# A change to a kernel

A Trainium2 kernel in Tile for eight cores. Each change is traced through the code before it is run; then its result is given, and at the end why.

## The inputs

From the reference program:

~~~python
kernel_name = 'mk_adj_ffn_d1_adj_256_b664ec'
~~~

The reference program's inputs, by name, type and shape, before any split over the cores:

~~~text
x: bfloat16 [3327, 256]
adj: bfloat16 [3327, 3327]
L0_gnn_W: bfloat16 [256, 256]
L0_gnn_We: bfloat16 [8, 1]
L0_gnn_be: bfloat16 [8]
L0_gnn_a_src: bfloat16 [8, 32]
L0_gnn_a_dst: bfloat16 [8, 32]
L0_gnn_Wr: bfloat16 [256, 256]
L0_gnn_br: bfloat16 [256]
L0_ffn_ln1_w: bfloat16 [256]
L0_ffn_ln2_w: bfloat16 [256]
L0_ffn_wq: bfloat16 [256, 256]
L0_ffn_wk: bfloat16 [128, 256]
L0_ffn_wv: bfloat16 [128, 256]
L0_ffn_wo: bfloat16 [256, 256]
L0_ffn_router_w: bfloat16 [8, 256]
L0_ffn_w1: bfloat16 [8, 682, 256]
L0_ffn_w2: bfloat16 [8, 256, 682]
L0_ffn_w3: bfloat16 [8, 682, 256]
~~~

## The kernel

This version passes the check below. Parts that the changes do not touch are left out, as marked.

~~~python
import numpy as np
from concourse import mybir, bass
import concourse.tile as tile
F32, F16, BF16 = mybir.dt.float32, mybir.dt.float16, mybir.dt.bfloat16
U16, U32 = mybir.dt.uint16, mybir.dt.uint32
ALU = mybir.AluOpType
ACT = mybir.ActivationFunctionType
AX = mybir.AxisListType
N, NPAD, M, P, T, C = 3327, 3328, 416, 104, 4, 256
KS = 6
K1 = KS + 1
NV = 24
HID = 682
NKT = 26
GROUPS = [list(range(8))]
HCH = [(j * 128, min(128, HID - j * 128)) for j in range(6)]
WPK = 2 * HID * 2 + 6 * C
def input_shard_spec():
    e = ("core_a", "core_b", "hbm")
    return {"L0_ffn_w1": (e, None, None), "L0_ffn_w2": (e, None, None), "L0_ffn_w3": (e, None, None)}
def _rope_const():
    inv = 1.0 / 10000.0 ** (np.arange(0, 64, 2, dtype=np.float32) / 64)
# ... lines 23 to 33 left out
    return out
def _mask_const():
    r = np.arange(8)[:, None, None]
    u = np.arange(16)[None, :, None]
    v = np.arange(16)[None, None, :]
    out = np.zeros((8, 128, 16), np.float32)
    for c in range(8):
        out[c] = np.where(8 * u + r <= 8 * v + c, 0.0, -1e30).reshape(128, 16)
    return out
def kernel(tc, ins, outs):
# ... lines 44 to 48 left out
    V, S, G, PE, SY = nc.vector, nc.scalar, nc.gpsimd, nc.tensor, nc.sync
# ... lines 50 to 66 left out
    with ExitStack() as st:
        pc = st.enter_context(tc.tile_pool(name="const", bufs=1))
        pd = st.enter_context(tc.tile_pool(name="dramp", bufs=1, space=bass.MemoryType.DRAM))
        def ct(name, shape, dt):
            return pc.tile(shape, dt, name=name)
        xt = ct("xt", [P, T, C], BF16)
# ... lines 73 to 76 left out
        wn = ct("n_L0_gnn_W", [128, 2, C], BF16)
        S.dma_start(out=wn[:], in_=ins["L0_gnn_W"][:, :].rearrange("(a p) c -> p a c", p=128))
        cp = ct("cp", [128, 128 + 128 + 2 * NV + 16], F32)
        S.dma_start(out=cp[:], in_=cpack_d[:, :])
        ident = cp[:, 0:128]
        ltri = cp[0:P, 128:256]
        iotav = cp[0:P, 256:256 + 2 * NV].rearrange("p (a v) -> p a v", a=2)
        hsel = cp[:, 256 + 2 * NV:].rearrange("p (a h) -> p a h", a=2)
        asd = ct("asd", [128, 2, 2], BF16)
        S.dma_start(out=asd[:, 0, :], in_=ins["L0_gnn_a_dst"][:, :].flatten().rearrange("(a p) -> p a", p=128))
        S.dma_start(out=asd[:, 1, :], in_=ins["L0_gnn_a_src"][:, :].flatten().rearrange("(a p) -> p a", p=128))
        idb = ct("idb", [128, 128], BF16)
        V.tensor_copy(idb[:], ident)
        S.preload_act_table_set("natural_log_exp_and_others")
        eps5 = ct("eps5", [128, 1], F32)
# ... lines 92 to 100 left out
        x1 = ct("x1", [P, T, C], F32)
# ... lines 102 to 118 left out
        with ExitStack() as sa:
            pa = sa.enter_context(tc.tile_pool(name="pa", bufs=1))
            pk = sa.enter_context(tc.tile_pool(name="pk", bufs=2))
            pp = sa.enter_context(tc.tile_pool(name="ppA", bufs=1, space=bass.MemoryType.PSUM))
            adv = adj[0:3320, :].rearrange("(m r) c -> r m c", r=8)
            adt = [pa.tile([P, NPAD], BF16, name="adt%d" % t, tag="adt", bufs=3) for t in range(T)]
            for t in range(T):
                V.memset(adt[t][:, N:NPAD], 0.0)
            def load_adj(t):
                if t < 3:
                    SY.dma_start(out=adt[t][:, 0:N], in_=adv[bass.ds(pid, 1), t * P:(t + 1) * P, :].rearrange("o p c -> (o p) c"))
                else:
                    SY.dma_start(out=adt[t][0:103, 0:N], in_=adv[bass.ds(pid, 1), 312:415, :].rearrange("o p c -> (o p) c"))
                    SY.dma_start(out=adt[t][103:104, 0:N], in_=adj[bass.ds(lastr, 1), :])
            dmask = pa.tile([P, 8 * P], BF16, name="dmask")
            SY.dma_start(out=dmask[:], in_=dmask_d[bass.ds(pid, 1), :, :].rearrange("o p j -> (o p) j"))
            load_adj(0)
            dgb = pa.tile([P, T], BF16, name="dgb")
# ... lines 137 to 147 left out
            load_adj(3)
            def load_w(name, rows):
                t = ct("n_" + name, [128, rows // 128, C], BF16)
                SY.dma_start(out=t[:], in_=ins[name][:, :].rearrange("(a p) c -> p a c", p=128))
                return t
# ... lines 153 to 182 left out
            keys = [pa.tile([P, NPAD], U32, name="key%d" % i) for i in range(2)]
            for i in range(2):
                kv16 = keys[i][:].bitcast(U16).rearrange("p (j two) -> p j two", two=2)
                G.iota(kv16[:, :, 0].rearrange("p (m r) -> p m r", r=8), pattern=[[1, M], [M, 8]], base=0, channel_multiplier=0,
                       allow_small_or_imprecise_dtypes=True)
            def transpose_to(dst_fn, src, nchunk, rows=128):
                for a in range(nchunk):
                    for ck in range(2):
                        ps = pp.tile([128, 128], BF16, name="ptr", tag="ptr", bufs=2)
                        PE.transpose(ps[:, 0:rows], src[0:rows, a, ck * 128:(ck + 1) * 128], idb[0:rows, 0:rows])
                        dst_fn(ps, ck, a)
            WT = pa.tile([128, 2, 256], BF16, name="WT")
            WrT = pa.tile([128, 2, 256], BF16, name="WrT")
            def perm_dst(dst):
                def f(ps, ck, a):
                    S.copy(dst[:, ck, :].rearrange("p (d h) -> p h d", h=8)[:, a * 4:(a + 1) * 4, :],
                           ps[:].rearrange("p (h d) -> p h d", d=32))
                return f
            def plain_dst(dst):
                def f(ps, ck, a):
                    S.copy(dst[:, ck, a * 128:(a + 1) * 128], ps[:])
                return f
            def dup_transpose(dst, rot, src, nch):
                nh = 2 * nch
                for ck in range(2):
                    ps = pp.tile([128, 2, 128], BF16, name="pdup", tag="ptr", bufs=2)
                    for a in range(nch):
                        PE.transpose(ps[:, a, :], src[:, a, ck * 128:(ck + 1) * 128], idb[:])
                    flat = ps[:, 0:nch, :].rearrange("p a f -> p (a f)")
                    S.copy(dst[:, ck, :, :, :], flat.rearrange("p (h d) -> p h d", h=nh).unsqueeze(2).to_broadcast([128, nh, 2, 64]))
                    pv = flat.rearrange("p (h two d) -> p h two d", two=2, d=32)
                    for hf in range(2):
                        (S.copy if hf else V.tensor_copy)(
                            rot[:, ck, :, :, hf * 32:hf * 32 + 32], pv[:, :, 1 - hf, :].unsqueeze(2).to_broadcast([128, nh, 2, 32]))
            transpose_to(perm_dst(WT), wn, 2)
            ablk = pa.tile([128, 2, 16], BF16, name="ablk")
            for a in range(2):
                for k in range(2):
                    V.tensor_scalar(ablk[:, a, k * 8:(k + 1) * 8], hsel[:, a, :], asd[:, k, a:a + 1], None, ALU.mult)
            wsd = pa.tile([128, 2, 16], F16, name="wsd")
            for ck in range(2):
                ps = pp.tile([128, 16], F32, name="pwsd", tag="ptr", bufs=2)
                for a in range(2):
                    PE.matmul(ps[:], lhsT=wn[:, a, ck * 128:(ck + 1) * 128], rhs=ablk[:, a, :], start=(a == 0), stop=(a == 1))
                V.tensor_copy(wsd[:, ck, :], ps[:])
            def rsqrt_act(dst, src, eps, tmp):
                S.activation(tmp, src, ACT.Ln, bias=eps)
                S.activation(dst, tmp, ACT.Exp, scale=-0.5)
            xnT = pa.tile([128, 2, 2, M], F16, name="xnT")
            htab = nc.dram_tensor("htab", [NPAD, 272], U16)
            hrow = pa.tile([P, T, 272], U16, name="hrow")
            pay = pa.tile([P, T, 3, 21], F32, name="pay")
            G.memset(pay[:, :, 1:3, 12:13], 0.0)
            Gts = [pa.tile([128, 2, K1, 272], U16, name="Gt%d" % i) for i in range(2)]
            for i in range(2):
                G.memset(Gts[i][96:128, :, KS, :], 0)
            mv = pa.tile([P, T, 2], F32, name="mv")
            rs = pa.tile([P, T], F32, name="rs")
            for t in range(T):
                bs = pk.tile([P, 6], F32, name="bs")
                V.bn_stats(bs[:], xt[:, t, :])
                V.bn_aggr(mv[:, t, :], bs[:])
            lt = pa.tile([P, T], F32, name="lt")
            rsqrt_act(rs[:], mv[:, :, 1], eps5[0:P, :], lt[:])
            for t in range(T):
                xn = pk.tile([P, C], F32, name="xn")
                V.tensor_scalar(xn[:], xt[:, t, :], mv[:, t, 0:1], rs[:, t:t + 1], ALU.subtract, ALU.mult)
                ps = pp.tile([128, 2, P], F32, name="pxn", tag="pxn")
                for ck in range(2):
                    PE.transpose(ps[:, ck, :], xn[:, ck * 128:(ck + 1) * 128], ident[0:P, 0:P])
                hi = xnT[:, 0, :, t * P:(t + 1) * P]
                S.copy(hi, ps[:])
                V.tensor_tensor(xnT[:, 1, :, t * P:(t + 1) * P], ps[:], hi, ALU.subtract)
            def xn_matmul(ps, rhs, t, start, stop):
                for i, (hl, ck) in enumerate(((0, 0), (0, 1), (1, 0), (1, 1))):
                    PE.matmul(ps, lhsT=xnT[:, hl, ck, t * P:(t + 1) * P], rhs=rhs[:, ck, :], start=start and i == 0, stop=stop and i == 3)
            for t in range(T):
                ph = pp.tile([P, 272], F32, name="ph", tag="ph")
                xn_matmul(ph[:, 0:256], WT, t, True, True)
                xn_matmul(ph[:, 256:272], wsd, t, True, True)
                S.copy(hrow[:, t, 0:256].bitcast(F16), ph[:, 0:256])
                S.copy(Gts[t // 2][0:P, t % 2, KS, 0:256].bitcast(F16), ph[:, 0:256])
                V.tensor_copy(hrow[:, t, 256:272].bitcast(F32), ph[:, 256:264])
                G.tensor_copy(Gts[t // 2][0:P, t % 2, KS, 256:272], hrow[:, t, 256:272])
                V.tensor_tensor(pay[:, t, :, 13:21], ph[:, 264:272].unsqueeze(1).to_broadcast([P, 3, 8]),
                                beb[0:P, :].unsqueeze(1).to_broadcast([P, 3, 8]), ALU.add)
            with tc.collective(replica_groups=GROUPS, shared_outs=[htab[:, :]], sems=1) as cc:
                inc = cc.remote_dma_broadcast_einops(
                    htab[:, :].rearrange("(r t p) c -> p r t c", r=8, t=T), hrow[:], remote_sem=cc.sems[0],
                    repeat="R p t c -> S p R t c")
                cc.wait_inc(cc.sems[0], inc, acquire=[htab[:, :]])
            G.memset(vaug[:].bitcast(U32), 0x3C003C00)
            sel = pa.tile([P, T, 3, 128], F32, name="sel")
            G.memset(sel[:, :, 1:3, 0:P], 0.0)
            G.memset(sel[:, :, 0, P:128], 0.0)
            G.tensor_copy(sel[:, :, 0, 0:P], ident[0:P, 0:P].unsqueeze(1).to_broadcast([P, T, P]))
            NSEG = 8
            SEG = NPAD // NSEG
            B3 = [128, K1, 8]
            selT = pa.tile([128, T, 3, P], F32, name="selT")
            zb = pa.tile([128, T, K1, 8], F32, name="zb")
            nov = pa.tile([P, T, 2], F32, name="nov")
            def weights_a():
                transpose_to(perm_dst(WrT), wrn, 2)
                dup_transpose(wqT, wqR, wqn, 2)
                dup_transpose(wkT, wkR, wkn, 1)
            def weights_b():
                transpose_to(plain_dst(wvT), wvn, 1)
                transpose_to(plain_dst(woT), won, 2)
                for ck in range(2):
                    ps = pp.tile([128, 8], BF16, name="prw", tag="ptr", bufs=2)
                    PE.transpose(ps[:], rwn[:, ck * 128:(ck + 1) * 128], idb[0:8, 0:8])
                    V.tensor_copy(rwT[:, ck, :], ps[:])
                brp = pa.tile([1, 256], BF16, name="brp")
                V.tensor_copy(brp[:].rearrange("p (d h) -> p h d", h=8), brn[:].rearrange("p (h d) -> p h d", d=32))
                brp_[0] = brp
            def expert_in(wi, w, pp):
                dst = wpk[:, wi * 2 * HID:(wi + 1) * 2 * HID].rearrange("p (k f) -> p k f", k=2)
                for ck in range(2):
                    for jj in range(0, 6, 3):
                        ps = pp.tile([128, 3, 128], BF16, name="pwt", tag="pv", bufs=2)
                        tot = 0
                        for j in range(jj, jj + 3):
                            o, n = HCH[j]
                            PE.transpose(ps[:, j - jj, 0:n], w[0:n, j, ck * 128:(ck + 1) * 128], idb[0:n, 0:n])
                            tot += n
                        S.copy(dst[:, ck, jj * 128:jj * 128 + tot], ps[:].rearrange("p a b -> p (a b)")[:, 0:tot])
            def weights_c(pp):
                dst = wpk[:, 4 * HID:].rearrange("p (j c) -> p j c", c=C)
                for j in range(6):
                    o, n = HCH[j]
                    ps = pp.tile([128, 256], BF16, name="pw2", tag="pv", bufs=2)
                    for a in range(2):
                        PE.transpose(ps[0:n, a * 128:(a + 1) * 128], w2[:, a, o:o + n], idb[:])
                    S.copy(dst[0:n, j, :], ps[0:n, :])
            brp_ = [None]
            G.memset(wpk[:, 2 * HID * 2:], 0.0)
            for t in range(T):
                key = keys[t % 2]
                win = adt[t][:, 8 * P * t:8 * P * (t + 1)]
                (V if t < 2 else G).tensor_tensor(win, win, dmask[:], ALU.mult)
                S.copy(key[:].bitcast(BF16).rearrange("p (j two) -> p j two", two=2)[:, :, 1], adt[t][:])
                cand = pk.tile([P, NSEG * 8], F32, name="cand")
                kf = key[:].bitcast(F32)
                for s in range(NSEG):
                    V.max(cand[:, s * 8:(s + 1) * 8], kf[:, s * SEG:(s + 1) * SEG])
                top = pk.tile([P, 3, 8], F32, name="top")
                cand2 = pk.tile([P, NSEG * 8], F32, name="cand2")
                V.max(top[:, 0, :], cand[:])
                V.match_replace(cand2[:], top[:, 0, :], cand[:], -1e30)
                V.max(top[:, 1, :], cand2[:])
                V.match_replace(cand2[:], top[:, 1, :], cand2[:], -1e30)
                V.max(top[:, 2, :], cand2[:])
                tf = top[:].rearrange("p a b -> p (a b)")[:, 0:3 * KS]
                V.tensor_copy(pay[:, t, :, 0:KS], tf.bitcast(U16).rearrange("p (s k two) -> p s k two", two=2, k=KS)[:, :, :, 0])
                V.tensor_scalar(pay[:, t, :, KS:2 * KS], tf.bitcast(BF16).rearrange("p (s k two) -> p s k two", two=2, k=KS)[:, :, :, 1],
                                0.0, None, ALU.max)
                G.tensor_copy(pay[:, t, 0, 12:13], dgb[:, t:t + 1])
                ov = pk.tile([P, 2], F32, name="ov")
                V.tensor_scalar(ov[:], pay[:, t, 1:3, KS], 0.0, None, ALU.is_gt)
                V.tensor_scalar(nov[:, t, :], ov[:], -1.0, 1e30, ALU.add, ALU.mult)
                ppos = pp.tile([P, 1], F32, name="ppos", tag="psm", bufs=2)
                for i in range(2):
                    PE.matmul(ppos[:], lhsT=ltri[:, 0:P], rhs=ov[:, i:i + 1], start=(i == 0), stop=(i == 1))
                pos = pk.tile([P, 1], F32, name="pos")
                V.tensor_copy(pos[:], ppos[:])
                for i in range(2):
                    V.tensor_scalar(sel[:, t, 1 + i, P:128], iotav[:, i, :], pos[:], ov[:, i:i + 1], ALU.is_equal, ALU.mult)
                pv = pp.tile([128, 21], F32, name="pv", tag="psm", bufs=2)
                for i in range(3):
                    PE.matmul(pv[:], lhsT=sel[:, t, i, :], rhs=pay[:, t, i, :], start=(i == 0), stop=(i == 2))
                idx = pk.tile([128, KS], U32, name="idx", bufs=T)
                V.tensor_copy(idx[:], pv[:, 0:KS])
                vv = pk.tile([128, K1 + 8], F32, name="vv")
                V.tensor_copy(vv[:], pv[:, KS:21])
                for k in range(KS):
                    G.indirect_dma_start(out=Gts[t // 2][:, t % 2, k, :], out_offset=None, in_=htab[:, :],
                                         in_offset=bass.IndirectOffsetOnAxis(ap=idx[:, k:k + 1], axis=0))
                pst = pp.tile([128, 3, P], F32, name="pst", tag="pst")
                for i in range(3):
                    PE.matmul(pst[:, 0, :], lhsT=sel[:, t, i, :], rhs=ident[0:P, 0:P], start=(i == 0), stop=(i == 2))
                for i in range(2):
                    PE.matmul(pst[:, 1 + i, :], lhsT=sel[:, t, 1 + i, :], rhs=ident[0:P, 0:P], start=True, stop=True)
                S.copy(selT[:, t, :, :], pst[:])
                bias = pk.tile([128, K1], F32, name="bias")
                V.tensor_scalar(bias[:], vv[:, 0:K1], 0.0, -1e30, ALU.is_le, ALU.mult)
                z = zb[:, t, :, :]
                V.tensor_tensor(z, vv[:, 0:K1].unsqueeze(2).to_broadcast(B3), web[:].unsqueeze(1).to_broadcast(B3), ALU.mult)
                V.tensor_tensor(z, z, vv[:, K1:K1 + 8].unsqueeze(1).to_broadcast(B3), ALU.add)
                V.tensor_tensor(z, z, bias[:].unsqueeze(2).to_broadcast(B3), ALU.add)
                if t == 0:
                    weights_a()
                elif t == 1:
                    weights_b()
                    for u in range(T):
                        px = pp.tile([P, 256], F32, name="px", tag="ph")
                        PE.matmul(px[:], lhsT=idb[0:P, 0:P], rhs=xt[:, u, :].rearrange("p (h d) -> p d h", h=8), start=True, stop=False)
                        xn_matmul(px[:], WrT, u, False, False)
                        PE.matmul(px[:], lhsT=ones_r[:, 0:P], rhs=brp_[0][:], start=False, stop=True)
                        S.copy(x1[:, u, :].rearrange("p (h d) -> p d h", h=8), px[:].rearrange("p (d h) -> p d h", h=8))
            Gws, dns = {}, {}
            def combine_a(q):
                Gt = Gts[q]
                ts_ = slice(2 * q, 2 * q + 2)
                B4 = [128, 2, K1, 8]
                z2 = pk.tile(B4, F32, name="z2")
                zf = z2[:].rearrange("p t k h -> p (t k h)")
                V.tensor_tensor(z2[:], zb[:, ts_, :, :], Gt[:, :, :, 256:272].bitcast(F32), ALU.add)
                V.scalar_tensor_tensor(zf, zf, 0.2, zf, ALU.mult, ALU.max)
                zm = pk.tile([128, 2, 8], F32, name="zm")
                V.tensor_reduce(zm[:], z2[:].rearrange("p t k h -> p t h k"), AX.X, ALU.max)
                pmr = pp.tile([P, 2, 2, 8], F32, name="pmr", tag="psm", bufs=2)
                for i in range(2):
                    for u in range(2):
                        PE.matmul(pmr[:, i, u, :], lhsT=selT[:, 2 * q + u, 1 + i, :], rhs=zm[:, u, :], start=True, stop=True)
                mt = pk.tile([P, 3, 2, 8], F32, name="mt")
                V.tensor_tensor(mt[:, 0:2, :, :], pmr[:], nov[:, ts_, :].rearrange("p t i -> p i t").unsqueeze(3).to_broadcast([P, 2, 2, 8]), ALU.add)
                V.tensor_tensor(mt[:, 2, :, :], mt[:, 0, :, :], mt[:, 1, :, :], ALU.max)
                V.tensor_tensor(mt[:, 2, :, :], mt[:, 2, :, :], zm[0:P, :, :], ALU.max)
                pmt = pp.tile([128, 2, 8], F32, name="pmt", tag="psm", bufs=2)
                for u in range(2):
                    for i in range(3):
                        PE.matmul(pmt[:, u, :], lhsT=sel[:, 2 * q + u, i, :], rhs=mt[:, 2, u, :], start=(i == 0), stop=(i == 2))
                V.tensor_tensor(z2[:], z2[:], pmt[:].unsqueeze(2).to_broadcast(B4), ALU.subtract)
                S.activation(z2[:], z2[:], ACT.Exp)
                dn = pk.tile([128, 2, 8], F32, name="dn")
                for u in range(2):
                    Gw = pk.tile([128, K1, 256], F32, name="Gw")
                    V.tensor_tensor(Gw[:].rearrange("p k (d h) -> p k d h", h=8),
                                    Gt[:, u, :, 0:256].bitcast(F16).rearrange("p k (d h) -> p k d h", h=8),
                                    z2[:, u, :, :].unsqueeze(2).to_broadcast([128, K1, 32, 8]), ALU.mult)
                    if u == 0:
                        V.tensor_reduce(dn[:], z2[:].rearrange("p t k h -> p t h k"), AX.X, ALU.add)
                    Gws[2 * q + u], dns[2 * q + u] = Gw, dn
            def combine_b(t):
                Gw, dn = Gws[t], dns[t]
                pn = pp.tile([P, 264], F32, name="pn", tag="pn")
                for k in range(K1):
                    PE.matmul(pn[:, 0:256], lhsT=selT[:, t, 0, :], rhs=Gw[:, k, :], start=(k == 0), stop=(k == KS))
                PE.matmul(pn[:, 256:264], lhsT=selT[:, t, 0, :], rhs=dn[:, t % 2, :], start=True, stop=True)
                rdn = pk.tile([P, 8], F32, name="rdn")
                V.reciprocal(rdn[:], pn[:, 256:264])
                xg = pk.tile([P, 256], F32, name="xg")
                V.tensor_tensor(xg[:].rearrange("p (d h) -> p d h", h=8), pn[:, 0:256].rearrange("p (d h) -> p d h", h=8),
                                rdn[:].unsqueeze(1).to_broadcast([P, 32, 8]), ALU.mult)
                x1v = x1[:, t, :].rearrange("p (h d) -> p d h", h=8)
                V.tensor_tensor(x1v, xg[:].rearrange("p (d h) -> p d h", h=8), x1v, ALU.add)
                bs = pk.tile([P, 6], F32, name="bs2")
                V.bn_stats(bs[:], x1[:, t, :])
                m2 = pk.tile([P, 2], F32, name="m2")
                V.bn_aggr(m2[:], bs[:])
                sc = pk.tile([P, 6], F32, name="sc")
                rsqrt_act(sc[:, 0:1], m2[:, 1:2], eps5[0:P, :], sc[:, 1:2])
                V.tensor_scalar(sc[:, 4:5], m2[:, 0:1], sc[:, 0:1], -1.0, ALU.mult, ALU.mult)
                S.activation(y[:, t, :], x1[:, t, :], ACT.Identity, bias=sc[:, 4:5], scale=sc[:, 0:1])
                V.tensor_scalar(sc[:, 2:3], m2[:, 1:2], sc[:, 0:1], sc[:, 0:1], ALU.mult, ALU.mult)
                rsqrt_act(sc[:, 3:4], sc[:, 2:3], eps6[0:P, :], sc[:, 5:6])
                hh = pk.tile([P, C], F32, name="hh")
                S.activation(hh[:], y[:, t, :], ACT.Copy, scale=sc[:, 3:4])
                ps = pp.tile([128, 2, P], F32, name="phh", tag="pxn")
                for ck in range(2):
                    PE.transpose(ps[:, ck, :], hh[:, ck * 128:(ck + 1) * 128], ident[0:P, 0:P])
                for ck in range(2):
                    hi = hhT[:, ck, t * P:(t + 1) * P]
                    S.activation(hi, ps[:, ck, :], ACT.Copy, scale=lnwf[:, 0, ck:ck + 1])
                    V.scalar_tensor_tensor(hhL[:, ck, t * P:(t + 1) * P], ps[:, ck, :], lnwf[:, 0, ck:ck + 1], hi, ALU.mult, ALU.subtract)
            combine_a(0)
            combine_b(0)
            combine_b(1)
            combine_a(1)
            combine_b(2)
            combine_b(3)
        sw = st.enter_context(ExitStack())
        wall = sw.enter_context(tc.tile_pool(name="pwall", bufs=1)).tile([128, 8, WPK], BF16, name="wall")
        with ExitStack() as sb:
            pb = sb.enter_context(tc.tile_pool(name="pb", bufs=1))
            sq_ = sb.enter_context(ExitStack())
            pq = sq_.enter_context(tc.tile_pool(name="pq", bufs=2))
            qa = pb.tile([128, 4, M], F16, name="qa")
            vo = pq.tile([16, NKT, 128], F16, name="vo", bufs=1)
            kraw = pq.tile([128, 8, 2, M], F16, name="kraw", bufs=1)
            vall = pq.tile([128, NKT, 128], F16, name="vall", bufs=1)
            with tc.tile_pool(name="ppB1", bufs=2, space=bass.MemoryType.PSUM) as pp1:
                def proj(wt, wr, h, dst, lo):
                    p1 = pp1.tile([128, 512], F32, name="pq1", tag="pq1")
                    p2 = pp1.tile([128, 512], F32, name="pq2", tag="pq2")
                    for w, p in ((wt, p1), (wr, p2)):
                        for i, (src, ck) in enumerate(((hhT, 0), (hhT, 1), (hhL, 0), (hhL, 1))):
                            PE.matmul(p[:, 0:M], lhsT=w[:, ck, h, :, :].rearrange("p a d -> p (a d)"), rhs=src[:, ck, :], start=(i == 0), stop=(i == 3))
                    t1 = pq.tile([128, M], F32, name="t1")
                    t2 = pq.tile([128, M], F32, name="t2")
                    V.tensor_tensor(t1[:], p1[:, 0:M], rope[:, 0, :], ALU.mult)
                    V.tensor_tensor(t2[:], p2[:, 0:M], rope[:, 1, :], ALU.mult)
                    V.tensor_tensor(dst, t1[:], t2[:], ALU.add)
                    if lo:
                        G.tensor_tensor(t1[64:128, :], t1[64:128, :], t2[64:128, :], ALU.add)
                        G.tensor_tensor(dst[64:128, :], t1[64:128, :], dst[64:128, :], ALU.subtract)
                for g in range(2):
                    proj(wkT, wkR, g, ko[:, g, :], False)
                G.memset(ko[64:65, :, :], -1.0)
                for k0 in range(0, NKT, 4):
                    kn = min(4, NKT - k0)
                    pv = pp1.tile([16, 4, 128], F32, name="pv", tag="pv")
# ... lines 486 to 490 left out
                with tc.collective(replica_groups=GROUPS, shared_outs=[kraw[:], vall[:], wall[:]], sems=3) as cc:
# ... lines 492 to 498 left out
                    i3 = cc.remote_dma_broadcast_einops(wall[:], wpk[:], remote_sem=cc.sems[2], repeat="R p f -> S p R f")
                    cc.wait_inc(cc.sems[0], i1, acquire=[kraw[:]])
                    cc.wait_inc(cc.sems[1], i2, acquire=[vall[:]])
                    cc.wait_inc(cc.sems[2], i3, acquire=[wall[:]])
                for h in range(4):
                    proj(wqT, wqR, h, qa[:, h, :], True)
                ksq = pq.tile([64, 2, M], BF16, name="ksq", bufs=1)
                S.activation(ksq[:], ko[0:64, :, :], ACT.Square)
                psk = pp1.tile([1, 2, 512], F32, name="psk", tag="psk", bufs=1)
                for g in range(2):
                    PE.matmul(psk[:, g, 0:M], lhsT=ones_c[0:64, :], rhs=ksq[:, g, :], start=True, stop=True)
                kr = pq.tile([1, 2], F32, name="kr", bufs=1)
# ... lines 511 to 513 left out
                qsq = pq.tile([64, 4, M], BF16, name="qsq", bufs=1)
                lq = pq.tile([1, 4, M], F32, name="lq", bufs=1)
                for g in range(2):
                    S.activation(qsq[:, 2 * g:2 * g + 2, :], qa[0:64, 2 * g:2 * g + 2, :], ACT.Square)
                    psq = pp1.tile([1, 2, 512], F32, name="psq", tag="psk", bufs=1)
# ... lines 519 to 529 left out
            pw = sb.enter_context(tc.tile_pool(name="pw", bufs=2))
            yT = pb.tile([128, 2, M], F16, name="yT")
            with tc.tile_pool(name="ppB2", bufs=3, space=bass.MemoryType.PSUM) as pp2, \
                    tc.tile_pool(name="ppB3", bufs=1, space=bass.MemoryType.PSUM) as pp3:
                def scores(kt, g, dst):
                    n = M - 16 * kt
                    for hh_ in range(2):
                        d = dst[:, hh_, :]
                        PE.matmul(d, lhsT=kall[:, g, kt, :, :].rearrange("p r u -> p (r u)"),
                                  rhs=qa[:, 2 * g + hh_, 16 * kt:M], start=True, stop=False)
                        PE.matmul(d[:, 0:16], lhsT=idb[:], rhs=maskb[:], start=False, stop=True)
                for g in range(2):
                    po = pp3.tile([128, 2, 512], F32, name="po", tag="po")
                    for a in range(NKT // 2):
# ... lines 544 to 546 left out
                        ps = pp2.tile([128, 2, 512], F32, name="ps", tag="ps")
                        scores(pair[0], g, ps[:, :, 0:n0])
                        scores(pair[1], g, ps[:, :, n0:W2])
                        pt = pw.tile([128, 2, W2], BF16, name="pt2", bufs=3)
# ... lines 551 to 556 left out
                    rd = pw.tile([128, M], F32, name="rd")
# ... lines 558 to 562 left out
            with tc.tile_pool(name="ppB4", bufs=2, space=bass.MemoryType.PSUM) as pp4:
                for t in range(T):
                    ps = pp4.tile([P, 256], F32, name="pao", tag="pao")
# ... lines 566 to 568 left out
                    bs = pw.tile([P, 6], F32, name="bs3")
                    V.bn_stats(bs[:], x2[:, t, :])
                    m2 = pw.tile([P, 2], F32, name="m3")
                    V.bn_aggr(m2[:], bs[:])
                    sc = pw.tile([P, 4], F32, name="sc3")
                    V.scalar_tensor_tensor(sc[:, 0:1], m2[:, 0:1], m2[:, 0:1], m2[:, 1:2], ALU.mult, ALU.add)
                    rsqrt_act(sc[:, 2:3], sc[:, 0:1], eps6[0:P, :], sc[:, 1:2])
                    fl = pw.tile([P, C], F32, name="fl")
                    V.tensor_scalar(fl[:], x2[:, t, :], sc[:, 2:3], None, ALU.mult)
                    pt = pp4.tile([128, 2, P], F32, name="pfl", tag="pfl")
                    flf = pw.tile([128, 2, P], F32, name="flf")
# ... lines 580 to 584 left out
                    pl = pp4.tile([P, 8], F32, name="pl", tag="pl")
                    for ck in range(2):
                        PE.matmul(pl[:], lhsT=flf[:, ck, :], rhs=rwT[:, ck, :], start=(ck == 0), stop=(ck == 1))
                    lg = pw.tile([P, 8], F32, name="lg")
                    V.tensor_copy(lg[:], pl[:])
                    t8 = pw.tile([P, 8], F32, name="t8")
                    V.max(t8[:], lg[:])
                    sm = pw.tile([P, 4], F32, name="sm")
                    V.tensor_scalar(sm[:, 0:1], t8[:, 0:1], -1.0, None, ALU.mult)
                    ex = pw.tile([P, 8], F32, name="ex")
                    S.activation(ex[:], lg[:], ACT.Exp, bias=sm[:, 0:1], accum_out=sm[:, 1:2])
                    ez = pw.tile([P, 8], F32, name="ez")
# ... lines 597 to 600 left out
        with ExitStack() as sc_:
            pe_ = sc_.enter_context(tc.tile_pool(name="pe", bufs=1))
            ph_ = sc_.enter_context(tc.tile_pool(name="phx", bufs=2))
            ppc = sc_.enter_context(tc.tile_pool(name="ppC", bufs=2, space=bass.MemoryType.PSUM))
            acc = pe_.tile([P, T, C], F32, name="acc")
            G.tensor_tensor(acc[:], x1[:], x2[:], ALU.add)
            for e in range(8):
# ... lines 608 to 610 left out
                hT = ph_.tile([128, 6, M], BF16, name="hT")
                for j in range(6):
                    o, n = HCH[j]
                    p1 = ppc.tile([128, 512], F32, name="p1", tag="p1")
                    p3 = ppc.tile([128, 512], F32, name="p3", tag="p3")
# ... lines 616 to 619 left out
                    sl = ph_.tile([128, M], F32, name="sl")
                    S.activation(sl[0:n, :], p1[0:n, 0:M], ACT.Silu)
                    V.tensor_tensor(hT[0:n, j, :], sl[0:n, :], p3[0:n, 0:M], ALU.mult)
                for t in range(T):
                    py = ppc.tile([P, 256], F32, name="py", tag="py")
# ... lines 625 to 628 left out
            fin = pe_.tile([P, T, C], BF16, name="fin")
            V.tensor_copy(fin[:], acc[:])
            fall = pe_.tile([P, T, 8, C], BF16, name="fall")
            with tc.collective(replica_groups=GROUPS, shared_outs=[fall[:]], sems=1) as cc:
                inc = cc.remote_dma_broadcast_einops(fall[:], fin[:], remote_sem=cc.sems[0], repeat="R p t c -> S p t R c")
                cc.wait_inc(cc.sems[0], inc, acquire=[fall[:]])
            ov = out[0:2496, :].rearrange("(t p r) c -> p t (r c)", t=3, p=P)
            SY.dma_start(out=ov, in_=fall[:, 0:3, :, :].rearrange("p t r c -> p t (r c)"))
# ... lines 637 to 639 left out
~~~

## The check

Each version is built for the chip and then run in the instruction-level simulator with its race detector on. The run must end, and the outputs must be finite and agree with the reference within bounds. A version can fail by a data race, a semaphore race, a deadlock, NaN or inf, wrong values, a read of memory that it has not written, or a refusal by the build. The simulator fills memory that was never written with NaN and refuses most reads of bytes that still belong to an earlier tile. Tile gives a tile its slot at its first write; tiles of one tag take their slots in the order in which the code first writes them, while other ready work may be reordered; a deadlock over slots is found when the kernel is built.

## Change 1, to the kernel above

~~~diff
--- before.py
+++ after.py
@@ -214,72 +214,77 @@
                     for hf in range(2):
                         (S.copy if hf else V.tensor_copy)(
                             rot[:, ck, :, :, hf * 32:hf * 32 + 32], pv[:, :, 1 - hf, :].unsqueeze(2).to_broadcast([128, nh, 2, 32]))
-            transpose_to(perm_dst(WT), wn, 2)
-            ablk = pa.tile([128, 2, 16], BF16, name="ablk")
-            for a in range(2):
-                for k in range(2):
-                    V.tensor_scalar(ablk[:, a, k * 8:(k + 1) * 8], hsel[:, a, :], asd[:, k, a:a + 1], None, ALU.mult)
-            wsd = pa.tile([128, 2, 16], F16, name="wsd")
-            for ck in range(2):
-                ps = pp.tile([128, 16], F32, name="pwsd", tag="ptr", bufs=2)
+            with tc.high_priority():
+                transpose_to(perm_dst(WT), wn, 2)
+                ablk = pa.tile([128, 2, 16], BF16, name="ablk")
                 for a in range(2):
-                    PE.matmul(ps[:], lhsT=wn[:, a, ck * 128:(ck + 1) * 128], rhs=ablk[:, a, :], start=(a == 0), stop=(a == 1))
-                V.tensor_copy(wsd[:, ck, :], ps[:])
-            def rsqrt_act(dst, src, eps, tmp):
-                S.activation(tmp, src, ACT.Ln, bias=eps)
-                S.activation(dst, tmp, ACT.Exp, scale=-0.5)
-            xnT = pa.tile([128, 2, 2, M], F16, name="xnT")
-            htab = nc.dram_tensor("htab", [NPAD, 272], U16)
-            hrow = pa.tile([P, T, 272], U16, name="hrow")
-            pay = pa.tile([P, T, 3, 21], F32, name="pay")
-            G.memset(pay[:, :, 1:3, 12:13], 0.0)
-            Gts = [pa.tile([128, 2, K1, 272], U16, name="Gt%d" % i) for i in range(2)]
-            for i in range(2):
-                G.memset(Gts[i][96:128, :, KS, :], 0)
-            mv = pa.tile([P, T, 2], F32, name="mv")
-            rs = pa.tile([P, T], F32, name="rs")
-            for t in range(T):
-                bs = pk.tile([P, 6], F32, name="bs")
-                V.bn_stats(bs[:], xt[:, t, :])
-                V.bn_aggr(mv[:, t, :], bs[:])
-            lt = pa.tile([P, T], F32, name="lt")
-            rsqrt_act(rs[:], mv[:, :, 1], eps5[0:P, :], lt[:])
-            for t in range(T):
-                xn = pk.tile([P, C], F32, name="xn")
-                V.tensor_scalar(xn[:], xt[:, t, :], mv[:, t, 0:1], rs[:, t:t + 1], ALU.subtract, ALU.mult)
-                ps = pp.tile([128, 2, P], F32, name="pxn", tag="pxn")
+                    for k in range(2):
+                        V.tensor_scalar(ablk[:, a, k * 8:(k + 1) * 8], hsel[:, a, :], asd[:, k, a:a + 1], None, ALU.mult)
+                wsd = pa.tile([128, 2, 16], F16, name="wsd")
                 for ck in range(2):
-                    PE.transpose(ps[:, ck, :], xn[:, ck * 128:(ck + 1) * 128], ident[0:P, 0:P])
-                hi = xnT[:, 0, :, t * P:(t + 1) * P]
-                S.copy(hi, ps[:])
-                V.tensor_tensor(xnT[:, 1, :, t * P:(t + 1) * P], ps[:], hi, ALU.subtract)
-            def xn_matmul(ps, rhs, t, start, stop):
-                for i, (hl, ck) in enumerate(((0, 0), (0, 1), (1, 0), (1, 1))):
-                    PE.matmul(ps, lhsT=xnT[:, hl, ck, t * P:(t + 1) * P], rhs=rhs[:, ck, :], start=start and i == 0, stop=stop and i == 3)
-            for t in range(T):
-                ph = pp.tile([P, 272], F32, name="ph", tag="ph")
-                xn_matmul(ph[:, 0:256], WT, t, True, True)
-                xn_matmul(ph[:, 256:272], wsd, t, True, True)
-                S.copy(hrow[:, t, 0:256].bitcast(F16), ph[:, 0:256])
-                S.copy(Gts[t // 2][0:P, t % 2, KS, 0:256].bitcast(F16), ph[:, 0:256])
-                V.tensor_copy(hrow[:, t, 256:272].bitcast(F32), ph[:, 256:264])
-                G.tensor_copy(Gts[t // 2][0:P, t % 2, KS, 256:272], hrow[:, t, 256:272])
-                V.tensor_tensor(pay[:, t, :, 13:21], ph[:, 264:272].unsqueeze(1).to_broadcast([P, 3, 8]),
-                                beb[0:P, :].unsqueeze(1).to_broadcast([P, 3, 8]), ALU.add)
-            with tc.collective(replica_groups=GROUPS, shared_outs=[htab[:, :]], sems=1) as cc:
-                inc = cc.remote_dma_broadcast_einops(
-                    htab[:, :].rearrange("(r t p) c -> p r t c", r=8, t=T), hrow[:], remote_sem=cc.sems[0],
-                    repeat="R p t c -> S p R t c")
-                cc.wait_inc(cc.sems[0], inc, acquire=[htab[:, :]])
+                    ps = pp.tile([128, 16], F32, name="pwsd", tag="ptr", bufs=2)
+                    for a in range(2):
+                        PE.matmul(ps[:], lhsT=wn[:, a, ck * 128:(ck + 1) * 128], rhs=ablk[:, a, :], start=(a == 0), stop=(a == 1))
+                    V.tensor_copy(wsd[:, ck, :], ps[:])
+                def rsqrt_act(dst, src, eps, tmp):
+                    S.activation(tmp, src, ACT.Ln, bias=eps)
+                    S.activation(dst, tmp, ACT.Exp, scale=-0.5)
+                xnT = pa.tile([128, 2, 2, M], F16, name="xnT")
+                htab = nc.dram_tensor("htab", [NPAD, 272], U16)
+                hrow = pa.tile([P, T, 272], U16, name="hrow")
+                pay = pa.tile([P, T, 3, 21], F32, name="pay")
+                G.memset(pay[:, :, 1:3, 12:13], 0.0)
+                Gts = [pa.tile([128, 2, K1, 272], U16, name="Gt%d" % i) for i in range(2)]
+                for i in range(2):
+                    G.memset(Gts[i][96:128, :, KS, :], 0)
+                mv = pa.tile([P, T, 2], F32, name="mv")
+                rs = pa.tile([P, T], F32, name="rs")
+                for t in range(T):
+                    bs = pk.tile([P, 6], F32, name="bs")
+                    V.bn_stats(bs[:], xt[:, t, :])
+                    V.bn_aggr(mv[:, t, :], bs[:])
+                lt = pa.tile([P, T], F32, name="lt")
+                rsqrt_act(rs[:], mv[:, :, 1], eps5[0:P, :], lt[:])
+                for t in range(T):
+                    xn = pk.tile([P, C], F32, name="xn")
+                    V.tensor_scalar(xn[:], xt[:, t, :], mv[:, t, 0:1], rs[:, t:t + 1], ALU.subtract, ALU.mult)
+                    ps = pp.tile([128, 2, P], F32, name="pxn", tag="pxn")
+                    for ck in range(2):
+                        PE.transpose(ps[:, ck, :], xn[:, ck * 128:(ck + 1) * 128], ident[0:P, 0:P])
+                    hi = xnT[:, 0, :, t * P:(t + 1) * P]
+                    S.copy(hi, ps[:])
+                    V.tensor_tensor(xnT[:, 1, :, t * P:(t + 1) * P], ps[:], hi, ALU.subtract)
+                def xn_matmul(ps, rhs, t, start, stop):
+                    for i, (hl, ck) in enumerate(((0, 0), (0, 1), (1, 0), (1, 1))):
+                        PE.matmul(ps, lhsT=xnT[:, hl, ck, t * P:(t + 1) * P], rhs=rhs[:, ck, :], start=start and i == 0, stop=stop and i == 3)
+                for t in range(T):
+                    ph = pp.tile([P, 272], F32, name="ph", tag="ph")
+                    xn_matmul(ph[:, 0:256], WT, t, True, True)
+                    xn_matmul(ph[:, 256:272], wsd, t, True, True)
+                    S.copy(hrow[:, t, 0:256].bitcast(F16), ph[:, 0:256])
+                    S.copy(Gts[t // 2][0:P, t % 2, KS, 0:256].bitcast(F16), ph[:, 0:256])
+                    V.tensor_copy(hrow[:, t, 256:272].bitcast(F32), ph[:, 256:264])
+                    G.tensor_copy(Gts[t // 2][0:P, t % 2, KS, 256:272], hrow[:, t, 256:272])
+                    V.tensor_tensor(pay[:, t, :, 13:21], ph[:, 264:272].unsqueeze(1).to_broadcast([P, 3, 8]),
+                                    beb[0:P, :].unsqueeze(1).to_broadcast([P, 3, 8]), ALU.add)
+                with tc.collective(replica_groups=GROUPS, shared_outs=[htab[:, :]], sems=1) as cc:
+                    inc = cc.remote_dma_broadcast_einops(
+                        htab[:, :].rearrange("(r t p) c -> p r t c", r=8, t=T), hrow[:], remote_sem=cc.sems[0],
+                        repeat="R p t c -> S p R t c")
+                    cc.wait_inc(cc.sems[0], inc, acquire=[htab[:, :]])
             G.memset(vaug[:].bitcast(U32), 0x3C003C00)
             sel = pa.tile([P, T, 3, 128], F32, name="sel")
             G.memset(sel[:, :, 1:3, 0:P], 0.0)
             G.memset(sel[:, :, 0, P:128], 0.0)
             G.tensor_copy(sel[:, :, 0, 0:P], ident[0:P, 0:P].unsqueeze(1).to_broadcast([P, T, P]))
+            selb = pa.tile([P, T, 3, 128], BF16, name="selb")
+            G.tensor_copy(selb[:, :, 0, :], sel[:, :, 0, :])
+            G.memset(selb[:, :, 1:3, 0:P], 0.0)
+            selTb = pa.tile([128, T, 2, P], BF16, name="selTb")
             NSEG = 8
             SEG = NPAD // NSEG
             B3 = [128, K1, 8]
-            selT = pa.tile([128, T, 3, P], F32, name="selT")
+            selT = pa.tile([128, T, P], F32, name="selT")
             zb = pa.tile([128, T, K1, 8], F32, name="zb")
             nov = pa.tile([P, T, 2], F32, name="nov")
             def weights_a():
@@ -348,6 +353,7 @@
                 V.tensor_copy(pos[:], ppos[:])
                 for i in range(2):
                     V.tensor_scalar(sel[:, t, 1 + i, P:128], iotav[:, i, :], pos[:], ov[:, i:i + 1], ALU.is_equal, ALU.mult)
+                S.copy(selb[:, t, 1:3, P:128], sel[:, t, 1:3, P:128])
                 pv = pp.tile([128, 21], F32, name="pv", tag="psm", bufs=2)
                 for i in range(3):
                     PE.matmul(pv[:], lhsT=sel[:, t, i, :], rhs=pay[:, t, i, :], start=(i == 0), stop=(i == 2))
@@ -360,10 +366,11 @@
                                          in_offset=bass.IndirectOffsetOnAxis(ap=idx[:, k:k + 1], axis=0))
                 pst = pp.tile([128, 3, P], F32, name="pst", tag="pst")
                 for i in range(3):
-                    PE.matmul(pst[:, 0, :], lhsT=sel[:, t, i, :], rhs=ident[0:P, 0:P], start=(i == 0), stop=(i == 2))
+                    PE.matmul(pst[:, 0, :], lhsT=selb[:, t, i, :], rhs=idb[0:P, 0:P], start=(i == 0), stop=(i == 2))
                 for i in range(2):
-                    PE.matmul(pst[:, 1 + i, :], lhsT=sel[:, t, 1 + i, :], rhs=ident[0:P, 0:P], start=True, stop=True)
-                S.copy(selT[:, t, :, :], pst[:])
+                    PE.matmul(pst[:, 1 + i, :], lhsT=selb[:, t, 1 + i, :], rhs=idb[0:P, 0:P], start=True, stop=True)
+                S.copy(selTb[:, t, :, :], pst[:, 1:3, :])
+                S.copy(selT[:, t, :], pst[:, 0, :])
                 bias = pk.tile([128, K1], F32, name="bias")
                 V.tensor_scalar(bias[:], vv[:, 0:K1], 0.0, -1e30, ALU.is_le, ALU.mult)
                 z = zb[:, t, :, :]
@@ -381,45 +388,36 @@
                         PE.matmul(px[:], lhsT=ones_r[:, 0:P], rhs=brp_[0][:], start=False, stop=True)
                         S.copy(x1[:, u, :].rearrange("p (h d) -> p d h", h=8), px[:].rearrange("p (d h) -> p d h", h=8))
             Gws, dns = {}, {}
-            def combine_a(q):
-                Gt = Gts[q]
-                ts_ = slice(2 * q, 2 * q + 2)
-                B4 = [128, 2, K1, 8]
-                z2 = pk.tile(B4, F32, name="z2")
-                zf = z2[:].rearrange("p t k h -> p (t k h)")
-                V.tensor_tensor(z2[:], zb[:, ts_, :, :], Gt[:, :, :, 256:272].bitcast(F32), ALU.add)
+            def combine_a(t):
+                Gt = Gts[t // 2][:, t % 2, :, :]
+                z2 = pk.tile(B3, F32, name="z2")
+                zf = z2[:].rearrange("p k h -> p (k h)")
+                V.tensor_tensor(z2[:], zb[:, t, :, :], Gt[:, :, 256:272].bitcast(F32), ALU.add)
                 V.scalar_tensor_tensor(zf, zf, 0.2, zf, ALU.mult, ALU.max)
-                zm = pk.tile([128, 2, 8], F32, name="zm")
-                V.tensor_reduce(zm[:], z2[:].rearrange("p t k h -> p t h k"), AX.X, ALU.max)
-                pmr = pp.tile([P, 2, 2, 8], F32, name="pmr", tag="psm", bufs=2)
+                zm = pk.tile([128, 8], BF16, name="zm")
+                V.tensor_reduce(zm[:], z2[:].rearrange("p k h -> p h k"), AX.X, ALU.max)
+                pmr = pp.tile([P, 2, 8], F32, name="pmr", tag="psm", bufs=2)
                 for i in range(2):
-                    for u in range(2):
-                        PE.matmul(pmr[:, i, u, :], lhsT=selT[:, 2 * q + u, 1 + i, :], rhs=zm[:, u, :], start=True, stop=True)
-                mt = pk.tile([P, 3, 2, 8], F32, name="mt")
-                V.tensor_tensor(mt[:, 0:2, :, :], pmr[:], nov[:, ts_, :].rearrange("p t i -> p i t").unsqueeze(3).to_broadcast([P, 2, 2, 8]), ALU.add)
-                V.tensor_tensor(mt[:, 2, :, :], mt[:, 0, :, :], mt[:, 1, :, :], ALU.max)
-                V.tensor_tensor(mt[:, 2, :, :], mt[:, 2, :, :], zm[0:P, :, :], ALU.max)
-                pmt = pp.tile([128, 2, 8], F32, name="pmt", tag="psm", bufs=2)
-                for u in range(2):
-                    for i in range(3):
-                        PE.matmul(pmt[:, u, :], lhsT=sel[:, 2 * q + u, i, :], rhs=mt[:, 2, u, :], start=(i == 0), stop=(i == 2))
-                V.tensor_tensor(z2[:], z2[:], pmt[:].unsqueeze(2).to_broadcast(B4), ALU.subtract)
+                    PE.matmul(pmr[:, i, :], lhsT=selTb[:, t, i, :], rhs=zm[:], start=True, stop=True)
+                mt = pk.tile([P, 8], BF16, name="mt")
+                V.scalar_tensor_tensor(mt[:], pmr[:, 0, :], nov[:, t, 0:1], zm[0:P, :], ALU.add, ALU.max)
+                V.scalar_tensor_tensor(mt[:], pmr[:, 1, :], nov[:, t, 1:2], mt[:], ALU.add, ALU.max)
+                pmt = pp.tile([128, 8], F32, name="pmt", tag="psm", bufs=2)
+                for i in range(3):
+                    PE.matmul(pmt[:], lhsT=selb[:, t, i, :], rhs=mt[:], start=(i == 0), stop=(i == 2))
+                V.tensor_tensor(z2[:], z2[:], pmt[:].unsqueeze(1).to_broadcast(B3), ALU.subtract)
                 S.activation(z2[:], z2[:], ACT.Exp)
-                dn = pk.tile([128, 2, 8], F32, name="dn")
-                for u in range(2):
-                    Gw = pk.tile([128, K1, 256], F32, name="Gw")
-                    V.tensor_tensor(Gw[:].rearrange("p k (d h) -> p k d h", h=8),
-                                    Gt[:, u, :, 0:256].bitcast(F16).rearrange("p k (d h) -> p k d h", h=8),
-                                    z2[:, u, :, :].unsqueeze(2).to_broadcast([128, K1, 32, 8]), ALU.mult)
-                    if u == 0:
-                        V.tensor_reduce(dn[:], z2[:].rearrange("p t k h -> p t h k"), AX.X, ALU.add)
-                    Gws[2 * q + u], dns[2 * q + u] = Gw, dn
+                Gw = pk.tile([128, K1, 256], F32, name="Gw")
+                V.tensor_tensor(Gw[:].rearrange("p k (d h) -> p k d h", h=8),
+                                Gt[:, :, 0:256].bitcast(F16).rearrange("p k (d h) -> p k d h", h=8),
+                                z2[:].unsqueeze(2).to_broadcast([128, K1, 32, 8]), ALU.mult)
+                gs = pk.tile([128, 264], F32, name="gs")
+                V.tensor_reduce(gs[:, 256:264], z2[:].rearrange("p k h -> p h k"), AX.X, ALU.add)
+                V.tensor_reduce(gs[:, 0:256], Gw[:].rearrange("p k c -> p c k"), AX.X, ALU.add)
+                Gws[t] = gs
             def combine_b(t):
-                Gw, dn = Gws[t], dns[t]
                 pn = pp.tile([P, 264], F32, name="pn", tag="pn")
-                for k in range(K1):
-                    PE.matmul(pn[:, 0:256], lhsT=selT[:, t, 0, :], rhs=Gw[:, k, :], start=(k == 0), stop=(k == KS))
-                PE.matmul(pn[:, 256:264], lhsT=selT[:, t, 0, :], rhs=dn[:, t % 2, :], start=True, stop=True)
+                PE.matmul(pn[:], lhsT=selT[:, t, :], rhs=Gws[t][:], start=True, stop=True)
                 rdn = pk.tile([P, 8], F32, name="rdn")
                 V.reciprocal(rdn[:], pn[:, 256:264])
                 xg = pk.tile([P, 256], F32, name="xg")
@@ -438,7 +436,8 @@
                 V.tensor_scalar(sc[:, 2:3], m2[:, 1:2], sc[:, 0:1], sc[:, 0:1], ALU.mult, ALU.mult)
                 rsqrt_act(sc[:, 3:4], sc[:, 2:3], eps6[0:P, :], sc[:, 5:6])
                 hh = pk.tile([P, C], F32, name="hh")
-                S.activation(hh[:], y[:, t, :], ACT.Copy, scale=sc[:, 3:4])
+                V.tensor_tensor(sc[:, 3:4], sc[:, 3:4], sc[:, 0:1], ALU.mult)
+                V.tensor_scalar(hh[:], x1[:, t, :], m2[:, 0:1], sc[:, 3:4], ALU.subtract, ALU.mult)
                 ps = pp.tile([128, 2, P], F32, name="phh", tag="pxn")
                 for ck in range(2):
                     PE.transpose(ps[:, ck, :], hh[:, ck * 128:(ck + 1) * 128], ident[0:P, 0:P])
@@ -447,11 +446,10 @@
                     S.activation(hi, ps[:, ck, :], ACT.Copy, scale=lnwf[:, 0, ck:ck + 1])
                     V.scalar_tensor_tensor(hhL[:, ck, t * P:(t + 1) * P], ps[:, ck, :], lnwf[:, 0, ck:ck + 1], hi, ALU.mult, ALU.subtract)
             combine_a(0)
-            combine_b(0)
-            combine_b(1)
-            combine_a(1)
-            combine_b(2)
-            combine_b(3)
+            for t in range(T):
+                if t + 1 < T:
+                    combine_a(t + 1)
+                combine_b(t)
         sw = st.enter_context(ExitStack())
         wall = sw.enter_context(tc.tile_pool(name="pwall", bufs=1)).tile([128, 8, WPK], BF16, name="wall")
         with ExitStack() as sb:
~~~

### Trace

1. Hunks in diff order.
 - The WT / ablk / wsd / layer-norm / hrow / htab collective block moves under `tc.high_priority()`. Its text is otherwise unchanged (tags ptr, pxn, ph; one collective semaphore).
 - New `selb` [104,4,3,128] BF16 and `selTb` [128,4,2,104] BF16; `selT` shrinks to [128,4,104] F32.
 - Per t, `S.copy(selb[:, t, 1:3, P:128], ...)`; the pst matmuls take `selb` and `idb`; two copies leave pst.
 - `combine_a` works per t, with bf16 `zm` and `mt`, and sums Gw over k into `gs` [128,264]. `combine_b` uses one matmul into pn.
 - `hh` is computed from x1 on VectorE.
 - Call order: a(0), then a(t+1) before b(t).

2. high_priority. A `with` opens no Python scope, so `rsqrt_act`, `xnT`, `htab`, `hrow`, `pay`, `Gts` and `xn_matmul` remain visible later. Could the early collective wait stop work that another core needs? The broadcast needs `hrow`, made from xt, wn, asd, cp and beb. All eight cores run the same program, and nothing feeding `hrow` uses gathered data. Under the slot rule the ptr order stays WT transposes, then pwsd, then the weights tiles, and pxn and ph keep their order too. No cycle appears in the printed lines.

3. Who writes `selb`. For i=0, `G.tensor_copy(selb[:, :, 0, :], sel[:, :, 0, :])` reads 128 columns: 0:104 come from ident, 104:128 from `G.memset(sel[:, :, 0, P:128], 0.0)`. For i=1,2, columns 0:104 come from the memset and 104:128 from the S.copy at trip t, which follows the two `V.tensor_scalar` writes to `sel`. All columns are written before the pst matmuls in every trip. Values are 0 or 1, exact in bf16. `idb` is a bf16 copy of ident. GpSimd touches SBUF only.

4. pst. [128,3,104] F32 is 1248 bytes, one bank. Group 0 closes after i=2 before the two single matmuls start. The Trainium skill's PSUM page says that `first_mm` clears bits over the bank and not data; no group is still open, so group 0's sum survives. ScalarE makes both reads: 1:3 to `selTb` as [128,2,104], 0 to `selT` as [128,104]. Tag pst has one slot, and trip t+1 waits for both copies. All slices read later are written.

5. Does bf16 `zm` break the maximum? It is a max reduction, so output rounding selects a rounded maximum and accumulates no sum. Whether the builder's low-precision check also covers a max reduction is not shown: lines 50 to 66 are left out. That stays a risk without a finding.

6. Is the rounded shift consistent? For row p, mt = max(zm[p], pmr0+nov0, pmr1+nov1), one bf16 value. `selb` sends the same mt[p] to main partition p and to the overflow partitions of p. Numerator and denominator both use exp(z - mt), so the factor cancels in `V.reciprocal` and the multiply. For a logit near 10 the rounding is at most about 0.03; exp neither overflows nor vanishes.

7. Masked cases. An unused overflow partition has a zero selection column, so vv is 0, bias -1e30 and z about -2e29 after the 0.2 slope. In pmr its weight is 0, giving a finite zero. Its pmt is 0, and exp(-2e29) is 0. A row without overflow has nov = -1e30, so zm[p] wins.
 A main row with every slot masked would differ: z near -2e29 minus its bf16 rounding is of order 1e26, so exp would give inf or 0 instead of 1, then NaN. Does such a row occur? It needs no positive neighbour and `dgb` not positive. The lines making dgb are left out. The padding row loads a row through `adj[bass.ds(lastr, 1), :]` rather than zeros, but lastr and the adjacency values are not shown either. Nothing printed produces such a row; this is the weakest link.

8. Operand legality in combine_a. `V.scalar_tensor_tensor(mt[:], pmr[:, 0, :], nov[:, t, 0:1], zm[0:P, :], ...)` has one PSUM tensor, one SBUF tensor and a [104,1] F32 scalar, all starting at partition 0. The second call reads mt and writes it in place over identical bytes. The pmr matmuls are bf16 by bf16, K=128, M=104, N=8; pmt is K=104, M=128, N=8. `z2[:]` minus pmt broadcast over k is [128,7,8], with one PSUM input. Gts per-t slice is [128,7,272]; columns 256:272 as F32 give [128,7,8].

9. Sum order. Before: seven matmuls with `selT[:, t, 0, :]` summed Gw over k. Now `V.tensor_reduce(gs[:, 0:256], Gw "p c k")` sums seven F32 values, then one F32 matmul selects. Linear, the same total. Columns 256:264 carry dn[t], formerly `dn[:, t % 2, :]`. All 264 columns of gs are written. pn is 1056 bytes, inside one bank; its reads at 0:256 and 256:264 match.

10. Slots. gs, z2, Gw, zm and mt have two slots each in pk. Trip t=0: gs1 written, gs0 read. Trip 1: gs2 needs slot 0, whose reader b(0) stands earlier in the code. Trip 2: gs3 needs gs1's slot, read by b(1). In trip 3 no new combine_a runs. psm runs pmr, pmt per t with two slots, each released by VectorE inside the same combine_a. pn and pxn have one slot, drained within combine_b. No closed wait.

11. hh. Before: y*s3 with y = (x1 - mean)*rs. Now `V.tensor_tensor(sc[:, 3:4], sc[:, 3:4], sc[:, 0:1], ALU.mult)` and then (x1 - mean)*(s3*rs), identical up to rounding. sc[:, 0:1] and sc[:, 3:4] are both written earlier by `rsqrt_act`; m2[:, 0:1] comes from bn_aggr. Both pointer scalars are F32, so they share one dtype, as the Trainium skill's scalar-operand page requires.

12. Space per partition: selb +3072, selTb +1664, selT -3328, gs +2112, less the smaller z2, dn, zm and mt. Growth is below 3 KiB, and the total cannot be formed from the printed lines. PSUM tags remain ptr 2, pxn 1, ph 1, psm 2, pst 1, pn 1: eight banks.

13. Forecast: a pass is likeliest. The riskiest new access is the read of `selb` by the pst and pmt matmuls, closed by the copy of column block 0, the memset, and the per-t S.copy. Remaining doubts are the builder's view of a bf16 max reduction, met first if it refuses, and a fully masked row under the rounded shift.

Verdict before the run: it passes the check (chance of passing: 80 in 100).

### Result

The version passed the check.

## Why change 1 passed

A near version read memory that it had not written, or went out of bounds:

~~~text
concourse.bass_interp.WorkerFailure: Worker process crashed during simulation: 1 (exit code 1), 2 (exit code 1), 3 (exit code 1), 4 (exit code 1), 5 (exit code 1), 6 (exit code 1), 7 (exit code 1), 8 (exit code 1)
Worker 1 raised RuntimeError: Attempt to read data for sbuf tensor sel_387 (id: 80) accessed memory that's partially uninitialized
(The other workers' errors are in this exception's `raised`, and on stderr.)
~~~

From that version to this one:

~~~diff
--- before.py
+++ after.py
@@ -279,5 +279,6 @@
             G.tensor_copy(sel[:, :, 0, 0:P], ident[0:P, 0:P].unsqueeze(1).to_broadcast([P, T, P]))
             selb = pa.tile([P, T, 3, 128], BF16, name="selb")
-            G.tensor_copy(selb[:], sel[:])
+            G.tensor_copy(selb[:, :, 0, :], sel[:, :, 0, :])
+            G.memset(selb[:, :, 1:3, 0:P], 0.0)
             selTb = pa.tile([128, T, 2, P], BF16, name="selTb")
             NSEG = 8
~~~

The place most likely to break was the first filling of `selb`. When it is filled, `sel` is only partly written. `G.memset(sel[:, :, 1:3, 0:P], 0.0)` covers columns 0:104 of blocks 1 and 2. Block 0 gets columns 104:128 from `G.memset(sel[:, :, 0, P:128], 0.0)` and 0:104 from the ident copy. Columns 104:128 of blocks 1 and 2 are written only inside the t loop, by `V.tensor_scalar(sel[:, t, 1 + i, P:128], ...)`.

The near version copied everything with `G.tensor_copy(selb[:], sel[:])`. Its message names `sel_387` as "partially uninitialized", which fits the unwritten columns of those two blocks.

This version reads only the complete block: `G.tensor_copy(selb[:, :, 0, :], sel[:, :, 0, :])`. It zeroes columns 0:104 of blocks 1 and 2 in `selb` directly. It takes columns 104:128 in trip t with `S.copy(selb[:, t, 1:3, P:128], sel[:, t, 1:3, P:128])`, after both `V.tensor_scalar` writes and before the pst matmuls.

The deciding rule is the stated check, shown at work in the message: a copy that reads bytes never written fails, even where later code would overwrite the result.

On a chip. No chip run of this version is shown, and a pass in the simulator leaves that open.

The trace in hindsight. The forecast was right. Step 3 decided it: it lists the writers of both `sel` block 0 and every part of `selb` before the first read. The closing step named the matmul reads of `selb` as riskiest; the narrower danger was the early copy's read of `sel`, which step 3 had closed.

Step 2 is false on one input: `hrow` is not made from `beb`, which enters only `pay[:, t, :, 13:21]`. Its conclusion stands, since the other inputs it names are local too.

Step 10 is incomplete: "pmr, pmt per t with two slots" omits ppos and pv, which also carry tag psm. VectorE copies drain those in each trip, so the conclusion stands.

The pass settles step 5's doubt: the builder accepted the bf16 max reduction. It settles step 7 only for the test's inputs. Steps 5 and 7 leaned on left-out lines.

To carry over. When a tile filled in stages gains a second-precision copy, check that each copy's source range is already fully written at that point, and fill the stage-written columns only after their writers.
